# A change to a kernel

A Trainium2 kernel in raw Bass. Each change is traced through the code before it is run; then its result is given, and at the end why.

## The inputs

The reference program's inputs, by name, type and shape:

~~~text
x: float32 [8, 256, 128]
ctx_1024: float32 [8, 512, 128]
g_xattn: float32 [1]
g_ffn: float32 [1]
L0_xattn_ln_gamma: float32 [128]
L0_xattn_ln_beta: float32 [128]
L0_xattn_w_q: float32 [128, 1024]
L0_xattn_w_kv: float32 [128, 2048]
L0_xattn_w_out: float32 [1024, 128]
L0_xattn_b_out: float32 [128]
L0_xattn_gate: float32 [1]
L0_ffn_gate_w: float32 [128, 8]
L0_ffn_w1: float32 [8, 128, 512]
L0_ffn_w2: float32 [8, 512, 128]
~~~

## The kernel

This version passes the check below. Parts that the changes do not touch are left out, as marked.

~~~python
from contextlib import ExitStack
import concourse.bass as bass
from concourse import mybir
F32 = mybir.dt.float32
F32R = mybir.dt.float32r
F16 = mybir.dt.float16
BF16 = mybir.dt.bfloat16
U32 = mybir.dt.uint32
ALU = mybir.AluOpType
ACT = mybir.ActivationFunctionType
AX = mybir.AxisListType
P = 128
def gated_block(nc, x, ctx_1024, g_xattn, g_ffn, ln_gamma, ln_beta, w_q, w_kv, w_out, b_out, gate,
                gate_w, w1, w2, out):
    B, SQ, D = x.shape
    SK = ctx_1024.shape[1]
    INNER = w_q.shape[1]
    DH = 64
    H = INNER // DH
    PAIRS = H // 2
    QT = SQ // P
    KT = SK // P
    TT = B * QT
    E, _, F = w1.shape
    FT = F // P
    CAP = 160
    SLOTS = E * CAP
    ST_TILES = SLOTS // P
    SCALE = float(DH) ** -0.5
    EPS = 1e-5
    KQ = SK + SQ
    BQ, BK, AK, AQ = 0, SQ, KQ, KQ + SK
    STW = 2 * KQ
    H_QLO, H_KHI, H_QHI, H_KLO, H_QHI2 = 0, SQ, SQ + SK, 2 * SQ + SK, 2 * KQ
    HLW = 2 * KQ + SQ
    LIFT = 0.875
    AHEAD = 4
    BUFS = AHEAD
    DROPPED = 4096.0
    ROW = 2 * D + 2
    R_X, R_ID, R_PROB = D, 2 * D, 2 * D + 1
    table = nc.dram_tensor("experts_table", (SLOTS, ROW), F32).ap()
    with ExitStack() as ctx:
        def sb(name, shape, dt):
            return ctx.enter_context(nc.sbuf_tensor(name, shape, dt))
        def pb(name, shape, dt=F32):
            return ctx.enter_context(nc.psum_tensor(name, shape, dt))
        def sem(name):
            return ctx.enter_context(nc.semaphore(name))
        ident = sb("ident", [P, P], F32)
        gamma = sb("gamma", [P, 1], F32)
        beta = sb("beta", [P, 1], F32)
        gates = sb("gates", [P, 3], F32)
        tgates = sb("tgates", [P, 3], F32)
        gscale = sb("gscale", [P, 1], F32)
        w_hi = sb("w_hi", [P, 3 * INNER], F32R)
        w_lo = sb("w_lo", [P, 3 * INNER], F32R)
        wo = sb("wo", [P, PAIRS, D], F32)
        bo = sb("bo", [1, D], F32)
        ones1 = sb("ones1", [1, P], F32)
        X1 = sb("X1", [P, TT, D], F32)
        ctx_raw = sb("ctx_raw", [P, KT, D], F32)
        cT_hi = sb("cT_hi", [P, SK], F32R)
        cT_lo = sb("cT_lo", [P, SK], F32R)
        HL = sb("HL", [P, 2, HLW], F32R)
        ST = sb("ST", [P, BUFS, 2, STW], F32R)
        VH = sb("VH", [P, KT, H, DH + 2], F16)
        VL = sb("VL", [P, KT, H, DH], F16)
        P32 = sb("P32", [P, 2, KT * SQ], F32)
        PARTS = sb("PARTS", [P, 2, 2, 2, KT * SQ], F16)
        PHI, PLO = PARTS[:, 0], PARTS[:, 1]
        parts32 = PARTS[:].rearrange("p a b h n -> p (a b h n)").bitcast(F32)
        wraw = parts32[:, 0:3 * INNER]
        MX = sb("MX", [P, 2, 2, QT], F32)
        MXS = sb("MXS", [P, 2, QT, 2, 2], F32R)
        MROW = sb("MROW", [4, 2, SQ], F32R)
        rden = sb("rden", [P, 2, 2 * QT], F32)
        O = sb("O", [P, QT, INNER], F32)
        OT = sb("OT", [P, QT * PAIRS, P], F32)
        stats = sb("stats", [P, TT, 6], F32)
        mv = sb("mv", [P, TT, 2], F32)
        vv = sb("vv", [P, TT], F32)
        rstd = sb("rstd", [P, TT], F32)
        mhalf = sb("mhalf", [P, TT], F32)
        gw = sb("gw", [P, E], F32)
        row = sb("row", [P, QT, ROW], F32)
        tok, x_now = row[:, :, 0:D], row[:, :, R_X:R_X + D]
        tT = sb("tT", [P, QT * P], F32)
        mark = sb("mark", [P, 1], F32)
        pool_mark = sb("pool_mark", [P, 1], F32)
        lmax = sb("lmax", [P, QT], F32)
        lexp = sb("lexp", [P, QT, E], F32)
        lsum = sb("lsum", [P, QT], F32)
        prob1 = sb("prob1", [P, QT], F32)
        cand = sb("cand", [P, QT, E], F32)
        winners = sb("winners", [P, QT, E], F32)
        iota_e = sb("iota_e", [P, QT, E], F32)
        first = sb("first", [P, QT], F32)
        hot_padded = sb("hot_padded", [P, QT + 3, E], BF16)
        hot = hot_padded[:, 2:2 + QT, :]
        tri = sb("tri", [P, P], BF16)
        ones_bf = sb("ones_bf", [P, P], BF16)
        taken = sb("taken", [P, E], F32)
        rank = sb("rank", [P, QT, E], F32)
        rank_hot = sb("rank_hot", [P, QT, E], F32)
        pos = sb("pos", [P, QT], F32)
        slotf = sb("slotf", [P, QT], F32)
        over = sb("over", [P, QT], F32)
        slot_now = sb("slot_now", [P, QT], U32)
        ids = sb("ids", [P, TT], F32)
        empty = sb("empty", [P, ST_TILES], F32)
        target = sb("target", [P, ST_TILES], U32)
        w1s = sb("w1s", [P, E, F], F32)
        with ExitStack() as early:
            xT_hi = early.enter_context(nc.sbuf_tensor("xT_hi", [P, TT * P], F32R))
            xT_lo = early.enter_context(nc.sbuf_tensor("xT_lo", [P, TT * P], F32R))
        w2s = sb("w2s", [P, E, FT, D], F32)
        p32 = P32[:].rearrange("p h n -> p (h n)")
        xe = parts32[:, 0:ST_TILES * ROW].rearrange("p (t d) -> p t d", d=ROW)
        xeT = O[:].rearrange("p q n -> p (q n)")[:, 0:SLOTS]
        hT = VL[:].rearrange("p k h d -> p (k h d)").bitcast(F32)[:, 0:2 * FT * CAP]\
            .rearrange("p (b f c) -> p b f c", b=2, f=FT)
        yT = VH[:].rearrange("p k h d -> p (k h d)").bitcast(F32)[:, 0:SLOTS]
        yrows = p32[:, 0:SLOTS].rearrange("p (t d) -> p t d", d=D)
        zeros = O[:].rearrange("p q n -> p (q n)")
        ZERO_COLS = SLOTS // 2 // P * ROW
        psS = [pb(f"psS{i}", [P, 512]) for i in range(2)]
        psM = pb("psM", [P, QT, 512])
        psKQ = pb("psKQ", [P, 1024])
        psO = pb("psO", [P, 512])
        psX = pb("psX", [P, 512])
        ps_logits = psO[:, 264:264 + QT * E]
        ps_ranks = psO[:, 288:288 + (QT + 1) * E]
        x_in = sem("x_in")
        x_rest_in = sem("x_rest_in")
        small_in = sem("small_in")
# ... lines 137 to 167 left out
        max_done = sem("max_done")
        mt_psum = sem("mt_psum")
        mxs_hi_done = sem("mxs_hi_done")
        mxs_lo_done = sem("mxs_lo_done")
        mrow_done = sem("mrow_done")
        mrow_in = [sem(f"mrow_in{i}") for i in range(2)]
        score_psum = sem("score_psum")
# ... lines 175 to 216 left out
        def slots(b):
            for hp in range(PAIRS):
                yield b * PAIRS + hp, hp
        def back(b, hp, k):
            return (b, hp - k) if hp >= k else (b - 1, hp - k + PAIRS)
        def is_last(b):
            return isinstance(b, int) and b == B - 1
        def is_first(b):
            return isinstance(b, int) and b == 0
        def each_batch(eng, body):
            body(0)
            with eng.Fori(1, B - 1) as b:
                body(b)
            body(B - 1)
        def stack_value(b, hp):
            return b * (64 * PAIRS // BUFS) + 64 * (hp // BUFS + 1)
        def mrow_value(b, hp):
            return b * (32 * PAIRS // 2) + 32 * (hp // 2 + 1)
        def v_group(b, hp):
            if hp < KT:
                return (b, 1, hp)
            return None if is_last(b) else (b + 1, 0, hp - KT)
        OT_STEPS = {4: (0, 0), 6: (0, 1), 0: (1, 2), 1: (1, 3)}
        def ot_group(b, hp):
            if hp not in OT_STEPS or (is_first(b) and OT_STEPS[hp][0]):
                return (b, 2) if is_last(b) and hp == PAIRS - 1 else None
            return (b - OT_STEPS[hp][0], OT_STEPS[hp][1])
        PROJECT_STEP = 2
        CTX_STEP = KT - 1
        def next_pair(b, hp, k):
            return (b, hp + k) if hp + k < PAIRS else (b + 1, hp + k - PAIRS)
        HALF = INNER // 2
        W_PARTS = [(c, half) for half in range(2) for c in (1, 0, 2)]
        def w_cols(part):
            c, half = W_PARTS[part]
            return slice(c * INNER + half * HALF, c * INNER + (half + 1) * HALF)
        XCHUNKS = [(0, QT)] + [(t, min(t + 4, TT)) for t in range(QT, TT, 4)]
        X_STEPS = {0: 1, 1: 2, 2: 3, 5: 4}
        POOL_TILES = range(*XCHUNKS[1])
        DVE_TILES = [t for t in range(TT) if t not in POOL_TILES]
        def x_bank(i):
            return psX if i else psO
        def x_stage(i):
            n = P * (XCHUNKS[i][1] - XCHUNKS[i][0])
            return O[:, 1, INNER - n:INNER] if i else P32[:, 0, 0:n]
        def kq_banks(j):
            if j in (1, 3):
                return psS[0][:, 0:SK], psS[1][:, 0:SQ]
            return psKQ[:, 0:SK], psKQ[:, SK:KQ]
        V_BANKS = [psX, psO, psX, psO]
        MOMENTS_STEP, TOK_STEP, TOKT_STEP, LOGITS_STEP, RANKS_STEP = 3, 4, 5, 6, 7
        ROUTE = 16
        ROWS_AFTER = [-(-min(4 * P * (i + 1), SLOTS) // CAP) - 1 for i in range(3)]
        ROWS_BEFORE = [-(-(e + 1) * CAP // (4 * P)) for e in range(E)]
        block = ctx.enter_context(nc.Block())
        @block.sync
        def _(sp):
            def load_w(part):
                c, half = W_PARTS[part]
                cols = slice(half * HALF, (half + 1) * HALF)
                src = w_q[:, cols] if c == 0 else w_kv[:, (c - 1) * INNER + half * HALF:(c - 1) * INNER + (half + 1) * HALF]
                sp.dma_start(wraw[:, w_cols(part)], src).then_inc(w_in[part], 16)
            sp.dma_start(X1[:, 0:QT, :], x_t[:, 0:QT, :]).then_inc(x_in, 16)
            sp.dma_start(ctx_raw[:], ctx_t[0]).then_inc(ctx_in, 16)
            load_w(0)
            load_w(1)
            sp.dma_start(gamma[:], ln_gamma.rearrange("(p o) -> p o", o=1)).then_inc(small_in, 16)
            sp.dma_start(beta[:], ln_beta.rearrange("(p o) -> p o", o=1)).then_inc(small_in, 16)
            load_w(2)
            sp.dma_start(X1[:, QT:TT, :], x_t[:, QT:TT, :]).then_inc(x_rest_in, 16)
            for part in range(3, 6):
                load_w(part)
            for i, g in enumerate((g_xattn, gate, g_ffn)):
                sp.dma_start(gates[:, i:i + 1], g.rearrange("(o n) -> o n", o=1).to_broadcast([P, 1])).then_inc(tgates_in, 16)
            def stacks(b, hp):
                j = b * PAIRS + hp
                buf, par = hp % BUFS, hp % 2
                sp.wait_ge(kq_lo_done, 2 * j + 2)
                sp.wait_ge(kq_hi_done, 2 * j + 2)
                if not (is_first(b) and hp < BUFS):
                    sp.wait_ge(score_psum, 4 * j - 4 * (BUFS - 1))
                for h in range(2):
                    parts = HL[64 * h:64 * h + 64, par, :].bitcast(F32)
                    both = bass.AP(parts.tensor, parts.offset, [parts.ap[0], [SQ, 2], [1, KQ]])
                    sp.dma_start(ST[0:64, buf, h, :].bitcast(F32).rearrange("p (g n) -> p g n", g=2), both)\
                      .then_inc(stack_in[buf], 16)
                    sp.dma_start(ST[64:128, buf, h, AK:STW].bitcast(F32), parts[:, H_KLO:H_KLO + KQ])\
                      .then_inc(stack_in[buf], 16)
            def max_rows(b, hp):
                j = b * PAIRS + hp
                buf, par = hp % BUFS, hp % 2
                sp.wait_ge(mrow_done, j + 1)
                for h in range(2):
                    sp.dma_start(ST[64:66, buf, h, BQ:BK].bitcast(F32), MROW[2 * h:2 * h + 2, par, :].bitcast(F32))\
                      .then_inc(mrow_in[par], 16)
            def x1_store(b):
                sp.wait_ge(x1_done, B - 1 + QT if is_last(b) else b + 1)
                sp.dma_start(out_b[b], x_now).then_inc(x1_out, 16)
            for hp in range(AHEAD):
                stacks(0, hp)
            sp.wait_ge(stack_consts, 1)
            max_rows(0, 0)
            sp.dma_start(bo[:], b_out.rearrange("(o n) -> o n", o=1)).then_inc(wo_in, 16)
            sp.dma_start(wo[:], w_out.rearrange("(c p) n -> p c n", p=P)).then_inc(wo_in, 16)
            sp.dma_start(gw[:], gate_w).then_inc(exp_w_in, 16)
            def batch(b):
                for j, hp in slots(b):
                    if hp == 0 and not is_last(b):
                        sp.wait_ge(ctxt_psum, b + 1)
                        sp.dma_start(ctx_raw[:], ctx_t[b + 1]).then_inc(ctx_in, 16)
                    if not (is_last(b) and hp + 1 >= PAIRS):
                        max_rows(*next_pair(b, hp, 1))
                    if not (is_last(b) and hp + AHEAD >= PAIRS):
                        stacks(*next_pair(b, hp, AHEAD))
                    if hp == MOMENTS_STEP and not is_first(b):
                        x1_store(b - 1)
                    if is_first(b) and hp % (PAIRS // 4) == 1:
                        for e in (hp - 1, hp):
                            sp.dma_start(w1s[:, e, :], w1[e]).then_inc(exp_w_in, 16)
                    if is_last(b) and hp >= PAIRS - AHEAD:
                        if hp == PAIRS - AHEAD:
                            sp.wait_ge(kq_psum, B * PAIRS)
                        for e in (2 * (hp + AHEAD - PAIRS), 2 * (hp + AHEAD - PAIRS) + 1):
                            sp.dma_start(w2s[:, e], w2[e].rearrange("(c p) d -> p c d", p=P)).then_inc(w2_in, 16)
            each_batch(sp, batch)
            x1_store(B - 1)
            sp.wait_ge(scattered, 32 + 16 * TT)
            for i in range(3):
                tiles = slice(4 * i, min(4 * i + 4, ST_TILES))
                sp.dma_start(xe[:, tiles, :], table.rearrange("(t p) d -> p t d", p=P)[:, tiles, :]).then_inc(xe_in[i], 16)
            sp.wait_ge(x1_out, 16 * B)
            sp.wait_ge(out_done, 16 * ST_TILES)
        @block.gpsimd
        def _(pool):
            pool.memset(ident[:], 0.0).then_inc(ident_zero, 1)
            pool.wait_ge(ident_zero, 1)
            pool.affine_select(out=ident[:], in_=ident[:], compare_op=ALU.not_equal, fill=1.0, base=0,
                               pattern=[[-1, P]], channel_multiplier=1).then_inc(ident_ready, 1)
            pool.memset(mhalf[:], -0.5).then_inc(pool_consts, 1)
            pool.memset(ones1[:], 1.0).then_inc(pool_consts, 1)
            pool.wait_ge(pool_consts, 2)
            pool.memset(ST[:].bitcast(F32)[64:128, :, :, BQ:BK], LIFT).then_inc(stack_consts, 1)
            pool.wait_ge(vv_done, 1)
            pool.wait_ge(stack_consts, 1)
            pool.tensor_tensor(rstd[:, 0:QT], vv[:, 0:QT], mhalf[:, 0:QT], ALU.pow).then_inc(rstd_done, 1)
            pool.wait_ge(rstd_done, 1)
            pool.memset(ST[:].bitcast(F32)[64:128, :, :, BK:AK], 1.0).then_inc(stack_consts, 1)
            pool.wait_ge(stack_consts, 2)
            pool.memset(VH[:, :, :, DH:DH + 2], 1.0).then_inc(stack_consts, 1)
            for part in range(3, 6):
                cs = w_cols(part)
                pool.wait_ge(w_hi_done, part + 1)
                pool.tensor_tensor(w_lo[:, cs], wraw[:, cs], w_hi[:, cs].bitcast(F32), ALU.subtract)\
                    .then_inc(w_lo_rest_done, 1)
# ... lines 371 to 394 left out
            def token_rstd(b):
                pool.wait_ge(vv_done, 3 + b + 1)
                pool.tensor_tensor(rstd[:, 0:QT], vv[:, 0:QT], mhalf[:, 0:QT], ALU.pow).then_inc(rstd_done, 1)
            def scatter(b):
                pool.wait_ge(slot_done, b + 1)
                pool.wait_ge(scattered, 32 + b * 16 * QT)
                pool.wait_ge(x1_out, 16 * b + 16)
                pool.tensor_tensor(pool_mark[:], mhalf[:, 0:1], mhalf[:, 0:1], ALU.mult)
                for t in range(QT):
                    pool.indirect_dma_start(out=table, out_offset=bass.IndirectOffsetOnAxis(slot_now[:, t:t + 1], 0),
                                            in_=row[:, t, :], in_offset=None, bounds_check=SLOTS - 1,
                                            oob_is_err=False).then_inc(scattered, 16)
            def batch(b):
                for j, hp in slots(b):
                    for h in range(2):
                        par = hp % 2
                        pool.wait_ge(exp_done, 4 * j + 2 * h + 2)
                        pool.wait_ge(phi0_done if h == 0 else phi1_done, j + 1)
                        if not (is_first(b) and hp < 2):
                            pool.wait_ge(pv_done, 2 * j - 4 + h + 1)
                        pool.tensor_tensor(PLO[:, par, h, :], P32[:, h, :], PHI[:, par, h, :],
                                           ALU.subtract).then_inc(plo_done, 1)
                    if hp == MOMENTS_STEP and not is_first(b):
                        token_rstd(b - 1)
                    if hp == RANKS_STEP and not is_first(b):
                        scatter(b - 1)
            each_batch(pool, batch)
            token_rstd(B - 1)
            scatter(B - 1)
            pool.wait_ge(x1_out, 16 * B)
            pool.wait_ge(target_done, 2)
            for t in range(ST_TILES):
                pool.wait_ge(final_done, t + 1)
                pool.indirect_dma_start(out=out_rows, out_offset=bass.IndirectOffsetOnAxis(target[:, t:t + 1], 0),
                                        in_=yrows[:, t, :], in_offset=None, bounds_check=TT * P - 1,
                                        oob_is_err=False).then_inc(out_done, 16)
        @block.scalar
        def _(act):
            def split_w(part):
                cs = w_cols(part)
                act.wait_ge(w_in[part], 16)
                act.activation(w_hi[:, cs], wraw[:, cs], ACT.Copy).then_inc(w_hi_done, 1)
            def xt_hi(i):
                t0, t1 = XCHUNKS[i]
                act.wait_ge(xt_psum, i + 1)
                if i == 0:
                    act.wait_ge(small_in, 32)
                if i:
                    act.wait_ge(xt_lo_done, i)
                act.activation(x_stage(i), x_bank(i)[:, 0:P * (t1 - t0)], ACT.Identity, bias=beta[:, 0:1],
                               scale=gamma[:, 0:1]).then_inc(xt_f32, 1)
                act.wait_ge(xt_f32, i + 1)
                act.activation(xT_hi[:, P * t0:P * t1], x_stage(i), ACT.Copy).then_inc(xt_hi_done, 1)
            def ctxt_hi(b):
                act.wait_ge(ctxt_psum, b + 1)
                act.activation(cT_hi[:], psX[:], ACT.Copy).then_inc(ctxt_hi_done, 1)
            def kq_hi(b, hp):
                j = b * PAIRS + hp
                act.wait_ge(kq_psum, j + 1)
                if not (is_first(b) and hp < 2):
                    pb_, php = (b, hp - 2) if hp >= 2 else (b - 1, hp - 2 + PAIRS)
                    act.wait_ge(stack_in[php % BUFS], stack_value(pb_, php))
                k_psum, q_psum = kq_banks(j) if is_first(b) else kq_banks(0)
                if is_first(b) and hp in (1, 3):
                    act.activation(HL[:, hp % 2, H_KHI:H_KHI + SK], k_psum, ACT.Copy)
                    act.activation(HL[:, hp % 2, H_QHI:H_QHI + SQ], q_psum, ACT.Copy).then_inc(kq_hi_done, 1)
                else:
                    act.activation(HL[:, hp % 2, H_KHI:H_KHI + KQ], psKQ[:, 0:KQ], ACT.Copy).then_inc(kq_hi_done, 1)
                act.activation(HL[:, hp % 2, H_QHI2:H_QHI2 + SQ], q_psum, ACT.Copy).then_inc(kq_hi_done, 1)
            def max_row(b, hp):
                j = b * PAIRS + hp
                act.wait_ge(mt_psum, j + 1)
                if not (is_first(b) and hp < 2):
                    act.wait_ge(mrow_in[hp % 2], mrow_value(*back(b, hp, 2)))
                act.activation(MROW[:, hp % 2, :], psKQ[0:4, KQ:KQ + SQ], ACT.Copy).then_inc(mrow_done, 1)
            def v_hi(b, half, kt, bank=psX):
                n = b * 2 * KT + half * KT + kt
                act.wait_ge(v_psum, n + 1)
                act.activation(VH[:, kt, 8 * half:8 * half + 8, 0:DH],
                               bank[:].rearrange("p (h d) -> p h d", d=DH), ACT.Copy).then_inc(v_hi_done, 1)
            def tokt_copy(b, bank=psX):
                act.wait_ge(tokt_psum, b + 1)
                act.activation(tT[:], bank[:, 0:QT * P], ACT.Copy).then_inc(tokt_done, 1)
            def router_exp(b):
                act.wait_ge(route, b * ROUTE + 2)
                act.activation(lexp[:], cand[:], ACT.Exp).then_inc(lexp_done, 1)
            def ot_copy(b, i, bank=psX):
                act.wait_ge(ot_psum, b * 4 + i + 1)
                if not (is_first(b)):
                    act.wait_ge(proj_psum, b)
                act.activation(OT[:, 4 * i:4 * i + 4, :], bank[:].rearrange("p (t c) -> p t c", c=P),
                               ACT.Copy).then_inc(ot_done, 1)
            def exps(j, c, first_pairs):
                h = c // 2
                act.wait_ge(score_psum, 4 * j + c + 1)
                if not (first_pairs):
                    act.wait_ge(plo_done, 2 * j - 2 + h + 1)
                act.activation(P32[:, h, 512 * (c % 2):512 * (c % 2) + 512], psS[c % 2][:], ACT.Exp,
                               scale=SCALE).then_inc(exp_done, 1)
            split_w(0)
            ctxt_hi(0)
            xt_hi(0)
            split_w(1)
            split_w(2)
            for hp in range(AHEAD):
                kq_hi(0, hp)
                v_hi(0, 0, hp, V_BANKS[hp])
                if hp == 1:
                    for part in range(3, 6):
                        split_w(part)
            act.wait_ge(tgates_in, 48)
            act.activation(tgates[:], gates[:], ACT.Tanh).then_inc(tgate_done, 1)
            max_row(0, 0)
            act.wait_ge(xt_lo_done, 1)
            act.wait_ge(w_lo_rest_done, 3)
            def batch(b):
                for j, hp in slots(b):
                    start = is_first(b) and hp == 0
                    exps(j, 0, start)
                    exps(j, 1, start)
                    if not (is_last(b) and hp + 1 >= PAIRS):
                        max_row(*next_pair(b, hp, 1))
                    if not (is_last(b) and hp + AHEAD >= PAIRS):
                        kq_hi(*next_pair(b, hp, AHEAD))
                    if ot_group(b, hp):
                        ot_copy(*ot_group(b, hp))
                    if is_first(b) and hp in X_STEPS:
                        xt_hi(X_STEPS[hp])
                    if hp == TOKT_STEP and not is_first(b):
                        tokt_copy(b - 1)
                    if hp == CTX_STEP:
                        v_hi(*v_group(b, hp))
                    exps(j, 2, start)
                    exps(j, 3, start)
                    act.wait_ge(exp_done, 4 * j + 4)
                    if not (is_first(b) and hp < 2):
                        act.wait_ge(pv_done, 2 * j - 2)
                    act.activation(PHI[:, hp % 2, 1, :], P32[:, 1, :], ACT.Copy).then_inc(phi1_done, 1)
                    if v_group(b, hp) and hp != CTX_STEP:
                        v_hi(*v_group(b, hp))
# ... lines 535 to 542 left out
            for i in range(3):
                n = min(4, ST_TILES - 4 * i)
                act.wait_ge(xet_psum, i + 1)
                act.activation(xeT[:, 512 * i:512 * i + n * P], psS[i % 2][:, 0:n * P], ACT.Copy).then_inc(xet_done, 1)
            for e in range(E):
                for i in range(2):
                    act.wait_ge(h_psum, 2 * e + i + 1)
                    if e >= 2:
                        act.wait_ge(y_psum, e - 1)
                    act.activation(hT[:, e % 2, 2 * i:2 * i + 2, :],
                                   psM[:, i, 0:2 * CAP].rearrange("p (f c) -> p f c", f=2), ACT.Relu).then_inc(h_done, 1)
        @block.vector
        def _(dve):
            stats_count = [0]
            def moments(t0, t1):
                n = stats_count[0]
                for t in range(t0, t1):
                    dve.bn_stats(stats[:, t, :], X1[:, t, :]).then_inc(stats_done, 1)
                for t in range(t0, t1):
                    dve.wait_ge(stats_done, n + t - t0 + 1)
                    dve.bn_aggr(mv[:, t, :], stats[:, t, :]).then_inc(mv_done, 1)
                dve.wait_ge(mv_done, n + t1 - t0)
                stats_count[0] = n + t1 - t0
            def both_variances(t0, t1):
                dve.tensor_scalar(vv[:, t0:t1], mv[:, t0:t1, 1], 1.0 + EPS, EPS * EPS, ALU.mult, ALU.add)\
                   .then_inc(vv_done, 1)
            def split_w(part):
                cs = w_cols(part)
                dve.wait_ge(w_hi_done, part + 1)
                dve.tensor_tensor(w_lo[:, cs], wraw[:, cs], w_hi[:, cs].bitcast(F32), ALU.subtract).then_inc(w_lo_done, 1)
            def xn(i):
                if i >= 2:
                    dve.wait_ge(rstd_done, 3)
                for t in range(*XCHUNKS[i]):
                    dve.tensor_scalar(OT[:, t, :], X1[:, t, :], mv[:, t, 0:1], rstd[:, t:t + 1], ALU.subtract,
                                      ALU.mult).then_inc(xn_done, 1)
            def xt_lo(i):
                t0, t1 = XCHUNKS[i]
                dve.wait_ge(xt_hi_done, i + 1)
                dve.tensor_tensor(xT_lo[:, P * t0:P * t1], x_stage(i), xT_hi[:, P * t0:P * t1].bitcast(F32),
                                  ALU.subtract).then_inc(xt_lo_done, 1)
            def ctxt_lo(b):
                dve.wait_ge(ctxt_hi_done, b + 1)
                dve.tensor_tensor(cT_lo[:], psX[:], cT_hi[:].bitcast(F32), ALU.subtract).then_inc(ctxt_lo_done, 1)
            def kq_lo(b, hp):
                j = b * PAIRS + hp
                dve.wait_ge(kq_hi_done, 2 * j + 2)
                hl = HL[:, hp % 2, :]
                k_psum, q_psum = kq_banks(j) if is_first(b) else kq_banks(0)
                dve.tensor_tensor(hl[:, H_KLO:H_KLO + SK], k_psum,
                                  hl[:, H_KHI:H_KHI + SK].bitcast(F32), ALU.subtract).then_inc(kq_lo_done, 1)
                dve.tensor_tensor(hl[:, H_QLO:H_QLO + SQ], q_psum,
                                  hl[:, H_QHI:H_QHI + SQ].bitcast(F32), ALU.subtract).then_inc(kq_lo_done, 1)
            def v_lo(b, half, kt, bank=psX):
                n = b * 2 * KT + half * KT + kt
                dve.wait_ge(v_hi_done, n + 1)
                dve.tensor_tensor(VL[:, kt, 8 * half:8 * half + 8, :], bank[:].rearrange("p (h d) -> p h d", d=DH),
                                  VH[:, kt, 8 * half:8 * half + 8, 0:DH], ALU.subtract).then_inc(v_lo_done, 1)
            def row_max(b, hp, h):
                j = b * PAIRS + hp
                dve.wait_ge(smax_psum, 2 * j + h + 1)
                if not (is_first(b) and hp < 2):
                    dve.wait_ge(mt_psum, j - 1)
                dve.tensor_reduce(MX[:, hp % 2, h, :], psM[:], AX.X, ALU.max).then_inc(max_done, 1)
            def split_max(b, hp):
                j = b * PAIRS + hp
                maxima = MX[:, hp % 2].rearrange("p h q -> p q h")
                hi, lo = MXS[:, hp % 2, :, :, 0], MXS[:, hp % 2, :, :, 1]
                dve.wait_ge(max_done, 2 * j + 2)
                dve.tensor_scalar(hi, maxima, -1.0, None, ALU.mult).then_inc(mxs_hi_done, 1)
                dve.wait_ge(mxs_hi_done, j + 1)
                dve.scalar_tensor_tensor(out=lo, in0=maxima, scalar=-1.0, in1=hi.bitcast(F32), op0=ALU.mult,
                                         op1=ALU.subtract).then_inc(mxs_lo_done, 1)
            def normalise_heads(b, hp, start_of_all):
                j = b * PAIRS + hp
                sums = psO[:, 0:2 * QT * (DH + 1)].rearrange("p (g d) -> p g d", d=DH + 1)
                dve.wait_ge(pv_done, 2 * j + 2)
                dve.reciprocal(rden[:, hp % 2, :], sums[:, :, DH]).then_inc(rden_done, 1)
                dve.wait_ge(rden_done, j + 1)
                if hp % 2 == 0 and not is_first(b):
                    dve.wait_ge(ot_psum, b * 4 - 4 + hp // 2 + 1)
                if start_of_all:
                    dve.wait_ge(scattered, 32)
                o = O[:, :, P * hp:P * hp + P].rearrange("p q (h d) -> p h q d", h=2)
                dve.tensor_tensor(o, sums[:, :, 0:DH].rearrange("p (h q) d -> p h q d", h=2),
                                  rden[:, hp % 2, :].rearrange("p (h q) -> p h q", h=2).unsqueeze(3)
                                  .to_broadcast([P, 2, QT, DH]), ALU.mult).then_inc(norm_done, 1)
            def add_attention(b, banks=None):
                dve.wait_ge(proj_psum, b + 1)
                dve.wait_ge(scattered, 32 + b * 16 * QT)
                if banks:
                    for q, bank in enumerate(banks):
                        dve.scalar_tensor_tensor(out=x_now[:, q, :], in0=bank[:, 0:D], scalar=gscale[:, 0:1],
                                                 in1=X1[:, b * QT + q, :], op0=ALU.mult, op1=ALU.add).then_inc(x1_done, 1)
                    return
                dve.scalar_tensor_tensor(out=x_now, in0=psX[:, 0:QT * D].rearrange("p (q d) -> p q d", q=QT),
                                         scalar=gscale[:, 0:1], in1=X1[:, bass.ds(b * QT, QT), :], op0=ALU.mult,
                                         op1=ALU.add).then_inc(x1_done, 1)
            def token_moments(b):
                dve.wait_ge(x1_done, B - 1 + QT if is_last(b) else b + 1)
                dve.tensor_copy(mark[:], gscale[:])
                for q in range(QT):
                    dve.bn_stats(stats[:, q, :], x_now[:, q, :]).then_inc(stats_done, 1)
                dve.wait_ge(stats_done, TT + b * QT + QT)
                dve.tensor_copy(mark[:], gscale[:])
                for q in range(QT):
                    dve.bn_aggr(mv[:, q, :], stats[:, q, :]).then_inc(mv_done, 1)
                dve.wait_ge(mv_done, TT + b * QT + QT)
                dve.tensor_scalar(vv[:, 0:QT], mv[:, 0:QT, 1], EPS, None, ALU.add).then_inc(vv_done, 1)
            def tokens(b):
                dve.wait_ge(rstd_done, 3 + b + 1)
                for q in range(QT):
                    dve.tensor_scalar(tok[:, q, :], x_now[:, q, :], mv[:, q, 0:1], rstd[:, q:q + 1], ALU.subtract,
                                      ALU.mult).then_inc(tok_done, 1)
            def wide(a):
                return a.unsqueeze(2).to_broadcast([P, QT, E])
            def choose(b):
                n = b * ROUTE
                lg = ps_logits.rearrange("p (t e) -> p t e", e=E)
                dve.wait_ge(logit_psum, b + 1)
                dve.tensor_reduce(lmax[:], lg, AX.X, ALU.max).then_inc(route, 1)
                dve.wait_ge(route, n + 1)
                dve.tensor_tensor(cand[:], lg, wide(lmax[:]), ALU.subtract).then_inc(route, 1)
                dve.wait_ge(route, n + 2)
                dve.scalar_tensor_tensor(out=winners[:], in0=cand[:], scalar=0.0, in1=iota_e[:], op0=ALU.is_equal,
                                         op1=ALU.mult).then_inc(route, 1)
                dve.wait_ge(route, n + 3)
                dve.tensor_reduce(first[:], winners[:], AX.X, ALU.min).then_inc(route, 1)
# ... lines 671 to 782 left out
            def y_rows(i):
                dve.wait_ge(yrow_psum, i + 1)
                for n in range(min(4, ST_TILES - 4 * i)):
                    t = 4 * i + n
                    dve.scalar_tensor_tensor(out=yrows[:, t, :], in0=psS[i % 2][:, P * n:P * n + P],
                                             scalar=xe[:, t, R_PROB:R_PROB + 1], in1=xe[:, t, R_X:R_X + D],
                                             op0=ALU.mult, op1=ALU.add).then_inc(final_done, 1)
# ... lines 790 to 793 left out
                    if ROWS_AFTER[i] == e:
                        y_rows(i)
        @block.tensor
        def _(pe):
            def matmul3(dst, hi_l, lo_l, hi_r, lo_r):
                pe.matmul(dst, hi_l, hi_r, start=True, stop=False)
                pe.matmul(dst, hi_l, lo_r, start=False, stop=False)
                return pe.matmul(dst, lo_l, hi_r, start=False, stop=True)
            x_free = [None]
            def wait_x(free_when):
                if x_free[0]:
                    pe.wait_ge(*x_free[0])
                x_free[0] = free_when
            def ctx_transposes(b):
                pe.wait_ge(ctx_in, 16 * b + 16)
                wait_x((ctxt_lo_done, b + 1))
                for kt in range(KT):
                    last = pe.transpose(psX[:, P * kt:P * kt + P], ctx_raw[:, kt, :], ident[:])
                last.then_inc(ctxt_psum, 1)
            def k_project(b, hp):
                j = b * PAIRS + hp
                if not (is_first(b) and hp < 2):
                    pe.wait_ge(kq_lo_done, 2 * j - 2 if is_first(b) and hp < AHEAD else 2 * j)
                if hp == 0:
                    pe.wait_ge(ctxt_lo_done, b + 1)
                k_cols = slice(INNER + P * hp, INNER + P * hp + P)
                k_psum, _ = kq_banks(j) if is_first(b) else kq_banks(0)
                matmul3(k_psum, w_hi[:, k_cols], w_lo[:, k_cols], cT_hi[:], cT_lo[:])
            def q_project(b, hp):
                if not (is_first(b) and hp < AHEAD):
                    pe.wait_ge(mrow_done, b * PAIRS + hp - AHEAD + 2)
                q_cols = slice(P * hp, P * hp + P)
                xs = bass.ds(b * SQ, SQ)
                if not is_first(b) and hp == 0:
                    pe.wait_ge(xt_lo_done, len(XCHUNKS) if not isinstance(b, int) or b > 1 else 2)
                _, q_psum = kq_banks(b * PAIRS + hp) if is_first(b) else kq_banks(0)
                matmul3(q_psum, w_hi[:, q_cols], w_lo[:, q_cols], xT_hi[:, xs], xT_lo[:, xs])\
                    .then_inc(kq_psum, 1)
            def v_project(b, half, kt, bank=psX):
                if bank is psX:
                    wait_x((v_lo_done, b * 2 * KT + half * KT + kt + 1))
                pe.wait_ge(ctxt_lo_done, b + 1)
                cs = slice(P * kt, P * kt + P)
                ws = slice(2 * INNER + 512 * half, 2 * INNER + 512 * half + 512)
                matmul3(bank[:], cT_hi[:, cs], cT_lo[:, cs], w_hi[:, ws], w_lo[:, ws]).then_inc(v_psum, 1)
            def max_scores(b, hp, h):
                j = b * PAIRS + hp
                buf = hp % BUFS
                if h == 0:
                    pe.wait_ge(stack_in[buf], stack_value(b, hp))
                if not (is_first(b) and hp == 0 and h == 0):
                    pe.wait_ge(max_done, 2 * j + h)
                for qt in range(QT):
                    last = pe.matmul(psM[:, qt, :], ST[:, buf, h, AQ + P * qt:AQ + P * qt + P],
                                     ST[:, buf, h, AK:AQ], start=True, stop=True)
                last.then_inc(smax_psum, 1)
            def max_transpose(b, hp, kq_before):
                j = b * PAIRS + hp
                pe.wait_ge(mxs_lo_done, j + 1)
                pe.wait_ge(kq_lo_done, 2 * kq_before)
                for qt in range(QT):
                    maxima = MXS[:, hp % 2, qt].bitcast(F32).rearrange("p h r -> p (h r)")
                    last = pe.transpose(psKQ[0:4, KQ + P * qt:KQ + P * qt + P], maxima, ident[:])
                last.then_inc(mt_psum, 1)
            def scores(b, hp, c):
                j = b * PAIRS + hp
                buf, h = hp % BUFS, c // 2
                if c == 0:
                    pe.wait_ge(mrow_in[hp % 2], mrow_value(b, hp))
                if not (is_first(b) and hp == 0 and c < 2):
                    pe.wait_ge(exp_done, 4 * j + c - 1)
                for i in range(2):
                    kt = 2 * (c % 2) + i
                    dst = psS[c % 2][:, SQ * i:SQ * i + SQ]
                    pe.matmul(dst, ST[:, buf, h, AK + P * kt:AK + P * kt + P], ST[:, buf, h, AQ:STW], start=True, stop=False)
                    last = pe.matmul(dst, ST[:, buf, h, BK + P * kt:BK + P * kt + P], ST[:, buf, h, BQ:BK],
                                     start=False, stop=True)
                last.then_inc(score_psum, 1)
            def values(b, hp, h):
                j = b * PAIRS + hp
                par, head = hp % 2, 2 * hp + h
                pe.wait_ge(plo_done, 2 * j + h + 1)
                if h == 0:
                    if not (is_first(b) and hp == 0):
                        pe.wait_ge(norm_done, j)
                    if hp % 4 == 0:
                        pe.wait_ge(v_lo_done, b * 2 * KT + KT * (hp // 4 + 1))
                for qt in range(QT):
                    g = (h * QT + qt) * (DH + 1)
                    for kt in range(KT):
                        cs = slice(SQ * kt + P * qt, SQ * kt + P * qt + P)
                        phi, plo = PHI[:, par, h, cs], PLO[:, par, h, cs]
                        first_, last_ = kt == 0, kt == KT - 1
                        pe.matmul(psO[:, g:g + DH + 1], phi, VH[:, kt, head, 0:DH + 1], start=first_, stop=False)
                        pe.matmul(psO[:, g:g + DH], phi, VL[:, kt, head, :], start=False, stop=False)
                        last = pe.matmul(psO[:, g:g + DH + 1], plo, VH[:, kt, head, 0:DH + 1], start=False,
                                         stop=last_)
                last.then_inc(pv_done, 1)
            def o_transposes(b, i, bank=psX):
                if bank is psX:
                    wait_x((ot_done, b * 4 + i + 1))
                pe.wait_ge(norm_done, b * PAIRS + 2 * i + 2)
                for n in range(4):
                    pair, qt = divmod(4 * i + n, QT)
                    last = pe.transpose(bank[:, P * n:P * n + P], O[:, qt, P * pair:P * pair + P], ident[:])
                last.then_inc(ot_psum, 1)
            def tok_transposes(b, bank=psX):
                if bank is psX:
                    wait_x((tokt_done, b + 1))
                pe.wait_ge(tok_done, b * QT + QT)
                for q in range(QT):
                    last = pe.transpose(bank[:, P * q:P * q + P], tok[:, q, :], ident[:])
                last.then_inc(tokt_psum, 1)
            def logits(b):
                pe.wait_ge(tokt_done, b + 1)
                pe.wait_ge(exp_w_in, 16 + 16 * E)
                for q in range(QT):
                    last = pe.matmul(ps_logits[:, E * q:E * q + E], tT[:, P * q:P * q + P], gw[:], start=True, stop=True)
                last.then_inc(logit_psum, 1)
            def ranks(b):
                pe.wait_ge(route, b * ROUTE + 5)
                for i, (counts, c) in enumerate(((tri, 2), (ones_bf, 1), (ones_bf, 0))):
                    last = pe.matmul(ps_ranks, counts[:], hot_padded[:, c:c + QT + 1, :].rearrange("p t e -> p (t e)"),
                                     start=(i == 0), stop=(i == 2))
                last.then_inc(pos_psum, 1)
            def project_last(b, pairs):
                if not pairs[0]:
                    pe.wait_ge(*x_free[0])
                pe.wait_ge(ot_done, b * 4 + (pairs[-1] + 1) // 2)
                for qt in range(QT):
                    dst = [psX, psM[:, 0]][qt][:, 0:D]
                    if not pairs[0]:
                        pe.matmul(dst, ones1[:], bo[:], start=True, stop=False)
                    for pair in pairs:
                        last = pe.matmul(dst, OT[:, pair * QT + qt, :], wo[:, pair, :], start=False,
                                         stop=(pair == PAIRS - 1))
                if pairs[-1] == PAIRS - 1:
                    last.then_inc(proj_psum, 1)
            def project(b):
                wait_x((x1_done, b + 1))
                pe.wait_ge(ot_done, b * 4 + 4)
                pe.wait_ge(wo_in, 32)
                for qt in range(QT):
                    dst = psX[:, D * qt:D * qt + D]
                    pe.matmul(dst, ones1[:], bo[:], start=True, stop=False)
                    for pair in range(PAIRS):
                        last = pe.matmul(dst, OT[:, pair * QT + qt, :], wo[:, pair, :], start=False,
                                         stop=(pair == PAIRS - 1))
                last.then_inc(proj_psum, 1)
            pe.wait_ge(ident_ready, 1)
            def x_transposes(i):
                if i:
                    wait_x((xt_f32, i + 1))
                t0, t1 = XCHUNKS[i]
                for t in range(t0, t1):
                    if t in POOL_TILES:
                        pe.wait_ge(xn_rest_done, POOL_TILES.index(t) + 1)
                    else:
                        pe.wait_ge(xn_done, DVE_TILES.index(t) + 1)
                    last = pe.transpose(x_bank(i)[:, P * (t - t0):P * (t - t0) + P], OT[:, t, :], ident[:])
                last.then_inc(xt_psum, 1)
            ctx_transposes(0)
# ... lines 956 to 1041 left out
            def rows_in(i):
                pe.wait_ge(xe_in[i], 16)
                if i == 2:
                    pe.wait_ge(xet_done, 1)
                for n in range(min(4, ST_TILES - 4 * i)):
                    last = pe.transpose(psS[i % 2][:, P * n:P * n + P], xe[:, 4 * i + n, 0:D], ident[:])
                last.then_inc(xet_psum, 1)
            def rows_out(i):
                pe.wait_ge(y_done, ROWS_AFTER[i] + 1)
                pe.wait_ge(xet_done, 3)
                if i == 2:
                    pe.wait_ge(final_done, 4)
                for n in range(min(4, ST_TILES - 4 * i)):
                    s = 4 * i + n
                    last = pe.transpose(psS[i % 2][:, P * n:P * n + P], yT[:, P * s:P * s + P], ident[:])
                last.then_inc(yrow_psum, 1)
            def up(e):
                for i in range(2):
                    if e:
                        pe.wait_ge(h_done, 2 * e - 1 + i)
                    for f in (2 * i, 2 * i + 1):
                        last = pe.matmul(psM[:, i, (f % 2) * CAP:(f % 2) * CAP + CAP], w1s[:, e, P * f:P * f + P],
                                         xeT[:, e * CAP:(e + 1) * CAP], start=True, stop=True)
                    last.then_inc(h_psum, 1)
            def down(e):
                pe.wait_ge(h_done, 2 * e + 2)
                if e >= 2:
                    pe.wait_ge(y_done, e - 1)
                for f in range(FT):
                    last = pe.matmul([psO, psX][e % 2][:, 0:CAP], w2s[:, e, f, :], hT[:, e % 2, f, :],
                                     start=(f == 0), stop=(f == FT - 1))
                last.then_inc(y_psum, 1)
# ... lines 1074 to 1087 left out
_INS = ['x', 'ctx_1024', 'g_xattn', 'g_ffn', 'L0_xattn_ln_gamma', 'L0_xattn_ln_beta', 'L0_xattn_w_q',
        'L0_xattn_w_kv', 'L0_xattn_w_out', 'L0_xattn_b_out', 'L0_xattn_gate', 'L0_ffn_gate_w',
        'L0_ffn_w1', 'L0_ffn_w2']
_OUTS = [((8, 256, 128), 'float32')]
def kernel(**inputs):
# ... lines 1093 to 1098 left out
    for name in _INS:
        a = _np.ascontiguousarray(inputs[name])
        arrays[f"in_{name}_dram"] = a
        args[name] = nc.dram_tensor(f"in_{name}_dram", a.shape, _mybir.dt.from_np(a.dtype), kind="ExternalInput").ap()
    for i, (shape, dtype) in enumerate(_OUTS):
        dt = _mybir.dt.from_np(_np.dtype(dtype))
        out = nc.dram_tensor(f"out_{i}_dram", shape, dt, kind="ExternalOutput").ap()
# ... lines 1106 to 1112 left out
~~~

## The check

Each version is built for the chip and then run in the instruction-level simulator with its race detector on. The run must end, and the outputs must be finite and agree with the reference within bounds. A version can fail by a data race, a semaphore race, a deadlock, NaN or inf, wrong values, a read of memory that it has not written, or a refusal by the build. The simulator fills memory that was never written with NaN and refuses most reads of bytes that still belong to an earlier tile.

## Change 1, to the kernel above

~~~diff
--- before.py
+++ after.py
@@ -72,8 +72,8 @@
         parts32 = PARTS[:].rearrange("p a b h n -> p (a b h n)").bitcast(F32)
         wraw = parts32[:, 0:3 * INNER]
         MX = sb("MX", [P, 2, 2, QT], F32)
-        MXS = sb("MXS", [P, 2, QT, 2, 2], F32R)
-        MROW = sb("MROW", [4, 2, SQ], F32R)
+        MXS = sb("MXS", [P, 2, 2, 2, QT], F32R)
+        MROW = sb("MROW", [4 * QT, 2, P], F32R)
         rden = sb("rden", [P, 2, 2 * QT], F32)
         O = sb("O", [P, QT, INNER], F32)
         OT = sb("OT", [P, QT * PAIRS, P], F32)
@@ -306,8 +306,10 @@
                 j = b * PAIRS + hp
                 buf, par = hp % BUFS, hp % 2
                 sp.wait_ge(mrow_done, j + 1)
-                for h in range(2):
-                    sp.dma_start(ST[64:66, buf, h, BQ:BK].bitcast(F32), MROW[2 * h:2 * h + 2, par, :].bitcast(F32))\
+                for i in range(2):
+                    dst = ST[64 + i:65 + i, buf, :, BQ:BK].bitcast(F32).rearrange("o h (q n) -> o h q n", q=QT)
+                    src = MROW[2 * QT * i:2 * QT * (i + 1), par, :].bitcast(F32)
+                    sp.dma_start(dst, src.rearrange("(o h q) n -> o h q n", o=1, h=2))\
                       .then_inc(mrow_in[par], 16)
             def x1_store(b):
                 sp.wait_ge(x1_done, B - 1 + QT if is_last(b) else b + 1)
@@ -466,7 +468,7 @@
                 act.wait_ge(mt_psum, j + 1)
                 if not (is_first(b) and hp < 2):
                     act.wait_ge(mrow_in[hp % 2], mrow_value(*back(b, hp, 2)))
-                act.activation(MROW[:, hp % 2, :], psKQ[0:4, KQ:KQ + SQ], ACT.Copy).then_inc(mrow_done, 1)
+                act.activation(MROW[:, hp % 2, :], psKQ[0:4 * QT, KQ:KQ + P], ACT.Copy).then_inc(mrow_done, 1)
             def v_hi(b, half, kt, bank=psX):
                 n = b * 2 * KT + half * KT + kt
                 act.wait_ge(v_psum, n + 1)
@@ -606,8 +608,8 @@
                 dve.tensor_reduce(MX[:, hp % 2, h, :], psM[:], AX.X, ALU.max).then_inc(max_done, 1)
             def split_max(b, hp):
                 j = b * PAIRS + hp
-                maxima = MX[:, hp % 2].rearrange("p h q -> p q h")
-                hi, lo = MXS[:, hp % 2, :, :, 0], MXS[:, hp % 2, :, :, 1]
+                maxima = MX[:, hp % 2]
+                hi, lo = MXS[:, hp % 2, 0], MXS[:, hp % 2, 1]
                 dve.wait_ge(max_done, 2 * j + 2)
                 dve.tensor_scalar(hi, maxima, -1.0, None, ALU.mult).then_inc(mxs_hi_done, 1)
                 dve.wait_ge(mxs_hi_done, j + 1)
@@ -851,10 +853,8 @@
                 j = b * PAIRS + hp
                 pe.wait_ge(mxs_lo_done, j + 1)
                 pe.wait_ge(kq_lo_done, 2 * kq_before)
-                for qt in range(QT):
-                    maxima = MXS[:, hp % 2, qt].bitcast(F32).rearrange("p h r -> p (h r)")
-                    last = pe.transpose(psKQ[0:4, KQ + P * qt:KQ + P * qt + P], maxima, ident[:])
-                last.then_inc(mt_psum, 1)
+                maxima = MXS[:, hp % 2].bitcast(F32).rearrange("p r h q -> p (r h q)")
+                pe.transpose(psKQ[0:4 * QT, KQ:KQ + P], maxima, ident[:]).then_inc(mt_psum, 1)
             def scores(b, hp, c):
                 j = b * PAIRS + hp
                 buf, h = hp % BUFS, c // 2
~~~

### Trace

1. The hunks in order.
 - `MXS` goes from `[P, 2, QT, 2, 2]` to `[P, 2, 2, 2, QT]`, and `MROW` from `[4, 2, SQ]` to `[4 * QT, 2, P]`. Both are SBUF F32R.
 - `max_rows` (SP queue): two DMAs per pair, now one per hi/lo part instead of one per head. It touches `ST` rows 64 and 65, `MROW` and `mrow_in[par]`.
 - `max_row` (ScalarE): copies `psKQ[0:8, 768:896]` instead of `psKQ[0:4, 768:1024]`.
 - `split_max` (VectorE): new views of `MX` and `MXS`.
 - `max_transpose` (TensorE): one transpose instead of two, into the second bank of `psKQ`.

2. Sizes. SQ = 256 gives QT = 2. `psX` takes four 128-column context transposes and fills `cT_hi[P, SK]`, so SK = 512, KT = 4 and KQ = 768. `MXS` holds 2·2·2·2·4 = 64 bytes per partition in both versions. `MROW` falls from 2·256·4 = 2048 bytes to 2·128·4 = 1024 bytes. Space does not grow.

3. Is the new layout of `MXS` filled fully and in the right order? `MX[:, par]` is `[P, h, q]`. `hi = MXS[:, par, 0]` and `lo = MXS[:, par, 1]` are also `[P, 2, 2]`. The `tensor_scalar` writes -max into hi, the wait `dve.wait_ge(mxs_hi_done, j + 1)` precedes the read of hi, and the second operation writes lo = -max - hi. All eight elements per partition have a writer, and `pe.wait_ge(mxs_lo_done, j + 1)` stands ahead of the transpose. VectorE accepts these SBUF operands at 4-byte alignment, and every one starts in quadrant 0. This closes.

4. Is the one transpose legal? Its input is 128 × 8, with `"p r h q -> p (r h q)"` contiguous, and its identity is 128 × 128. Its output `psKQ[0:8, 768:896]` starts at partition 0 and takes 512 bytes inside columns 512..1023, which is one bank. The output partition is 4r + 2h + q. The removed loop carried its increment on its last transpose and the single one now carries it, so `mt_psum` still rises by 1 per pair. The waits on `mxs_lo_done` and `kq_lo_done` stay.

5. Does `max_row` read only what was written? It reads 8 partitions and 128 columns, exactly the transposed block, after `act.wait_ge(mt_psum, j + 1)`. ScalarE may read PSUM, and `MROW[:, par, :]` is `[8, 128]`. Re-use of a `MROW` half at pair j waits on `mrow_in[hp % 2]`. Later writes into that bank by `q_project` keep their wait on `mrow_done`. Nothing here loses an ordering.

6. Do the semaphore counts hold? `max_rows` still issues two DMAs of 16, giving 32 per pair. `mrow_value(0, 0)` = 32, `mrow_value(0, 2)` = 64 and `mrow_value(1, 0)` = 32·4 + 32 = 160. Per batch each parity has four pairs, so 128 increments, which matches. `scores` waits for the full total before reading row 64 or 65 of either head. The first trip, a middle trip and the last all agree.

7. Does the DMA destination have the right meaning? For i = 0, `ST[64:65, buf, :, 0:256]` becomes `[1, 2, 2, 128]`: head step 1536 elements, q step 128, n step 1, all inside partition 64. For i = 1 the same on partition 65. Row 64 should hold hi and row 65 lo for both heads, and 4r + 2h + q with r = i gives this if the source is read as rows 4i..4i+3. The passing version put the same parts on the same rows. The destination is sound.

8. Is the DMA source sound? `src = MROW[4 * i:4 * i + 4, par, :]` is four partitions of 128 elements. `src.rearrange("(o h q) n -> o h q n", o=1, h=2)` splits the partition dim. With a row of 256 elements the dims are o: count 1, h: step 512 count 2, q: step 256 count 2, n: step 1 count 128. Dim 0 is o with one entry, while h and q step whole partitions. The Trainium skill (DMA: Bandwidth & Descriptors) states that an SBUF-side DMA pattern whose non-leading dim steps whole partitions builds and runs but mis-addresses: the partition comes from dim 0 only and later steps run along that partition's row.

9. Following that rule for pair 0, par = 0, i = 0. The DMA stays on partition 0. h = 0, q = 0 reads `MROW` elements 0..127, which is right. q = 1 reads elements 256..383, past the row, which ends at 256. h = 1 reads 512..639 and 768..895. The next declared tensors are `rden` (2·4 = 8 elements) and `O`, so if they follow directly the run covers `rden` and the early columns of `O`. `rden` is first written by `dve.reciprocal` in `normalise_heads(0, 0)`, after `pv_done`, which needs the scores that wait on this very DMA. These bytes are therefore unwritten at the first trip. For par = 1 the offsets begin at 128 and again leave the row from q = 1 on.

10. Could the pattern be harmless? Dropping the count-1 dim and merging h and q gives step 256 count 4, a plain partition dim; then the read would be rows 4i..4i+3 and correct. Whether the builder folds the pattern so, or the simulator indexes it flat, no printed line decides. As written, dim 0 is the count-1 `o`.

11. Left-out lines: parts of the TensorE schedule and the tail calls are not printed, but they call the changed functions without a changed signature.

12. Weighing. Transpose order, views, semaphore values and space close. The `MROW` source in `max_rows` remains: by the page's rule it leaves its tensor at the first pair and reads `rden`, whose writer comes later. Wrong finite values would need those bytes to be filled; the unwritten read comes ahead of that. The forecast is an access outside the tensor or to unwritten memory at the first `max_rows`, with real doubt because the dims could fold into one legal partition dim.

Verdict before the run: it reads memory that it has not written, or goes out of bounds (chance of passing: 45 in 100).

### Result

The version was refused by the build.

~~~text
AssertionError: Cannot rearrange SBTensorHandle or PSumTensorHandle across different partitions
  line 1106, in kernel: gated_block(nc, args['x'], args['ctx_1024'], args['g_xattn'], args['g_ffn'], args['L0_xattn_ln_gamma'],
  line 272, in gated_block: @block.sync
  line 320, in _: max_rows(0, 0)
  line 312, in max_rows: sp.dma_start(dst, src.rearrange("(o h q) n -> o h q n", o=1, h=2))\
~~~

## Trying a fix

Step 8 found it: the AssertionError at line 312 refuses its `src.rearrange("(o h q) n -> o h q n", o=1, h=2)`. A repair needs plain partition dims on both sides: order `MXS` as h, q, r, so each DMA moves two adjacent `MROW` rows to rows 64 and 65.

~~~diff
--- before.py
+++ after.py
@@ -73,5 +73,5 @@
         wraw = parts32[:, 0:3 * INNER]
         MX = sb("MX", [P, 2, 2, QT], F32)
-        MXS = sb("MXS", [P, 2, 2, 2, QT], F32R)
+        MXS = sb("MXS", [P, 2, 2, QT, 2], F32R)
         MROW = sb("MROW", [4 * QT, 2, P], F32R)
         rden = sb("rden", [P, 2, 2 * QT], F32)
@@ -232,5 +232,5 @@
             return b * (64 * PAIRS // BUFS) + 64 * (hp // BUFS + 1)
         def mrow_value(b, hp):
-            return b * (32 * PAIRS // 2) + 32 * (hp // 2 + 1)
+            return b * (32 * QT * PAIRS // 2) + 32 * QT * (hp // 2 + 1)
         def v_group(b, hp):
             if hp < KT:
@@ -307,9 +307,8 @@
                 buf, par = hp % BUFS, hp % 2
                 sp.wait_ge(mrow_done, j + 1)
-                for i in range(2):
-                    dst = ST[64 + i:65 + i, buf, :, BQ:BK].bitcast(F32).rearrange("o h (q n) -> o h q n", q=QT)
-                    src = MROW[2 * QT * i:2 * QT * (i + 1), par, :].bitcast(F32)
-                    sp.dma_start(dst, src.rearrange("(o h q) n -> o h q n", o=1, h=2))\
-                      .then_inc(mrow_in[par], 16)
+                for g in range(2 * QT):
+                    h, q = divmod(g, QT)
+                    sp.dma_start(ST[64:66, buf, h, BQ + P * q:BQ + P * q + P].bitcast(F32),
+                                 MROW[2 * g:2 * g + 2, par, :].bitcast(F32)).then_inc(mrow_in[par], 16)
             def x1_store(b):
                 sp.wait_ge(x1_done, B - 1 + QT if is_last(b) else b + 1)
@@ -610,5 +609,5 @@
                 j = b * PAIRS + hp
                 maxima = MX[:, hp % 2]
-                hi, lo = MXS[:, hp % 2, 0], MXS[:, hp % 2, 1]
+                hi, lo = MXS[:, hp % 2, :, :, 0], MXS[:, hp % 2, :, :, 1]
                 dve.wait_ge(max_done, 2 * j + 2)
                 dve.tensor_scalar(hi, maxima, -1.0, None, ALU.mult).then_inc(mxs_hi_done, 1)
@@ -854,5 +853,5 @@
                 pe.wait_ge(mxs_lo_done, j + 1)
                 pe.wait_ge(kq_lo_done, 2 * kq_before)
-                maxima = MXS[:, hp % 2].bitcast(F32).rearrange("p r h q -> p (r h q)")
+                maxima = MXS[:, hp % 2].bitcast(F32).rearrange("p h q r -> p (h q r)")
                 pe.transpose(psKQ[0:4 * QT, KQ:KQ + P], maxima, ident[:]).then_inc(mt_psum, 1)
             def scores(b, hp, c):
~~~

Both sides of every DMA are now `[2, 128]`, with no rearrange over partitions. The single transpose puts part r of head h, tile q on partition 4h + 2q + r. Four DMAs give 64 per pair, and the new `mrow_value` gives 64 for the first pair and 320 for pair 8, which match. Sizes stay. The remaining risks are a left-out line with the old count and a second fault behind the refusal. Chance of passing: 87 in 100.

The patched version passed the check.

The run confirms that the build accepts the four unsplit DMAs and that the new order and the count of 64 per pair agree with the check; it was not run on a chip. The patch cures the fault for the check and adds no wait. It keeps the single transpose and the single copy, and gives up the change's two DMAs per pair for four. No run tested one hunk alone.

## Why change 1 failed

The rule comes from the message: this builder refuses to rearrange an on-chip handle across partitions. Before the change the two lines needed no such split, because head h's two parts lay on adjacent rows, `MROW[2 * h:2 * h + 2, par, :]`, and went unsplit into `ST[64:66, buf, h, BQ:BK]`. The `dst` rearrange of the change splits only the free dim and was built before the refusal. The DMA page of the Trainium skill warns of the same pattern, but describes it as one that builds.

On a chip. The build refuses this version, so no program exists and nothing reaches a chip.

The trace in hindsight. Step 8 reached the faulty line and its broken property, "h and q step whole partitions", then let the page's words "builds and runs" decide that a program would exist. The message disagrees with those words for this builder call. Steps 9 and 12 carried the assumption on to a read of `rden`, which never happens.

Step 10 left open whether the builder folds the pattern; it does not get that far. The printed code gave a hint: the rearranges of on-chip tensors, such as `"p a b h n -> p (a b h n)"` and `"p (t d) -> p t d"`, keep `p` whole and alone, while dims are split with `p` on the DRAM side, as in `table.rearrange("(t p) d -> p t d", p=P)`. The changed line was the odd one out among those printed. That fits a refusal by the build but does not prove one, since a split that builds and mis-addresses would be avoided just the same.

For change 1 as written, the arithmetic of steps 2 to 6 stands: 32 per pair, `mrow_value(1, 0)` = 160, `MROW` 1024 bytes. The patched version doubles the first two to 64 and 320. Step 7's destination is sound in its indices.

To carry over. When a change in raw Bass rearranges an SBUF or PSUM tensor handle across its partitions, as here by splitting the partition dim into several dims, expect this builder to refuse the `rearrange` call itself, before asking which bytes the pattern would read.
